# A change to a kernel

A Trainium2 kernel in Tile. Each change is traced through the code before it is run; then its result is given, and at the end why.

## The inputs

From the reference program:

~~~python
kernel_name = 'mk_conv_preact_d4_conv_nhwc128_8b66a7'
~~~

The reference program's inputs, by name, type and shape:

~~~text
x: float32 [4, 128, 128, 128]
L0_conv_w_off: float32 [72, 128]
L0_conv_b_off: float32 [72]
L0_conv_w_def: float32 [128, 128, 3, 3]
L1_conv_W: float32 [9, 128, 128]
L2_conv_Wself: float32 [128, 128]
L2_conv_Wm: float32 [128, 128]
L2_conv_Wk: float32 [128, 128]
L3_conv_norm_g: float32 [128]
L3_conv_norm_b: float32 [128]
L3_conv_left_w: float32 [128, 128]
L3_conv_left_b: float32 [128]
L3_conv_right_w: float32 [128, 128]
L3_conv_right_b: float32 [128]
L3_conv_lgate_w: float32 [128, 128]
L3_conv_lgate_b: float32 [128]
L3_conv_rgate_w: float32 [128, 128]
L3_conv_rgate_b: float32 [128]
L3_conv_ogate_w: float32 [128, 128]
L3_conv_ogate_b: float32 [128]
L3_conv_onorm_g: float32 [128]
L3_conv_onorm_b: float32 [128]
L3_conv_to_out_w: float32 [128, 128]
L3_conv_to_out_b: float32 [128]
~~~

## The kernel

This version passes the check below. Parts that the changes do not touch are left out, as marked.

~~~python
from contextlib import ExitStack
from itertools import chain
import concourse.bass as bass
import concourse.tile as tile
from concourse import mybir
from concourse.masks import make_identity
from concourse._compat import with_exitstack
F32 = mybir.dt.float32
I32 = mybir.dt.int32
BF16 = mybir.dt.bfloat16
AF = mybir.ActivationFunctionType
ALU = mybir.AluOpType
# ... lines 13 to 15 left out
P = 128
B = 4
S = 128
NG = 4
NK = 9
NL = NK * NG
CG = P // NG
GS = 4
NGN = P // GS
PADW = S + 2
# ... lines 26 to 31 left out
RY, RX = 3, 4
SY, SX = RY + 2, RX + 2
NS = SY * SX
LG = 32
LANES = LG * NG
CH = 8
NXB = S // RX
NG_X = NXB // 4
NYB = S // RY + 1
NSPLIT = 3
NPART = 2 * NSPLIT
KROWS = NPART * NG + 1
NLY = 2 * 3 * NG
OW = PADW + 2
# ... lines 46 to 77 left out
def gn_free(nc, c, work, keep, psum, stats, tag):
# ... lines 79 to 90 left out
    wide = work.tile([P, 2, NGN, GS], F32, name="gf_wide")
    nc.vector.tensor_copy(wide[:, 0], mcol.unsqueeze(2).to_broadcast([P, NGN, GS]))
    nc.vector.tensor_copy(wide[:, 1], d.unsqueeze(2).to_broadcast([P, NGN, GS]))
    col = psum.tile([P, 2], F32, name="gn_ps2", tag="gn_ps")
    for i in range(2):
        nc.tensor.matmul(
            col[:, i : i + 1], lhsT=wide[:, i].rearrange("p g r -> p (g r)"),
# ... lines 98 to 102 left out
def gn_part(nc, c, work, keep, psum, stats, tag, at="gn_ps"):
# ... lines 104 to 112 left out
    var_ps = psum.tile([P, 1], F32, name="gn_ps4", tag=at)
    nc.tensor.matmul(var_ps, lhsT=c.gmean, rhs=d, start=True, stop=True)
    var = work.tile([P, 1], F32, name="gp_var")
    nc.vector.tensor_copy(var, var_ps)
    return (mean, *scale_shift(nc, c, keep, mean, var, tag))
def gn_steps(nc, c, work, keep, psum, stats, tag, got):
    n = stats.shape[2]
    mv = work.tile([P, NGN, 2], F32, name="gf_mv")
    for g in range(NGN):
        nc.vector.bn_aggr(mv[:, g, :], stats[:, g, :, :].rearrange("p n s -> p (n s)", n=n))
        if g % 8 == 7:
            yield
    mean_bc = psum.tile([P, NGN], F32, name="gn_ps", tag="gn_ps")
    mcol = work.tile([P, NGN], F32, name="gf_mcol")
    nc.vector.tensor_copy(mcol, mv[:, :, 0])
    yield
    nc.tensor.matmul(mean_bc, lhsT=c.mean, rhs=mcol, start=True, stop=True)
    yield
    d = work.tile([P, NGN], F32, name="gf_d")
    nc.vector.tensor_tensor(d, mcol, mean_bc, ALU.subtract)
    nc.vector.tensor_tensor(d, d, d, ALU.mult)
    nc.vector.tensor_tensor(d, d, mv[:, :, 1], ALU.add)
    wide = work.tile([P, 2, NGN, GS], F32, name="gf_wide")
    nc.vector.tensor_copy(wide[:, 0], mcol.unsqueeze(2).to_broadcast([P, NGN, GS]))
    nc.vector.tensor_copy(wide[:, 1], d.unsqueeze(2).to_broadcast([P, NGN, GS]))
    yield
    col = psum.tile([P, 2], F32, name="gn_ps2", tag="gn_ps")
    for i in range(2):
        nc.tensor.matmul(
            col[:, i : i + 1], lhsT=wide[:, i].rearrange("p g r -> p (g r)"),
            rhs=c.mean[:, 0:1], start=True, stop=True,
        )
    yield
    mvp = work.tile([P, 2], F32, name="gf_mvp")
    nc.vector.tensor_copy(mvp, col)
    yield
    got.extend(scale_shift(nc, c, keep, mvp[:, 0:1], mvp[:, 1:2], tag))
    yield
def deform_layer(tc, c, small, x, w_off, b_off, w_def, x1, tabs, offs, offys):
# ... lines 152 to 158 stand in the diff
        ps_t = ctx.enter_context(tc.tile_pool(name="l0ps_t", bufs=1, space=PSUM))
        ps_v = ctx.enter_context(tc.tile_pool(name="l0ps_v", bufs=2, space=PSUM))
        ps_c = ctx.enter_context(tc.tile_pool(name="l0ps_c", bufs=1, space=PSUM))
        NPY, NPX = RY + 1, RX
        NPH = NPY + NPX
        KS = 3
        keep = ctx.enter_context(tc.tile_pool(name="l0keep", bufs=2))
        one = ctx.enter_context(tc.tile_pool(name="l0one", bufs=1))
        two = ctx.enter_context(tc.tile_pool(name="l0two", bufs=2))
        three = ctx.enter_context(tc.tile_pool(name="l0three", bufs=3))
        woff = wp.tile([P, 2 * NL], F32, name="woff")
        boff = wp.tile([2 * NL, 1], F32, name="boff")
        wdef = wp.tile([P, NK, P], F32, name="wdef")
        wsum = wp.tile([2 * NL, 1], F32, name="wsum")
        ranges = wp.tile([2 * NL, 2, B * S // RO], F32, name="ranges")
        spread = wp.tile([P, NPH, LANES], BF16, name="spread")
        lane_y = wp.tile([LANES, RY], F32, name="lane_y")
        places = [wp.tile([P, KS, RY, OW], BF16, name=f"places_{i}") for i in range(3)]
        wide = wp.tile([2 * NL, RO, OW + 2], F32, name="offwide")
# ... lines 178 to 213 stand in the diff
                    "p g (y x) -> p g y x", x=SX
                )
            downi = one.tile([1, RY, LANES], I32, name="downi", tag="rows")
            nc.gpsimd.memset(downi, 0)
            for i in range(RY):
                nc.gpsimd.iota(
                    lanes(downi[:, i]), pattern=[[0, NG], [-1, SY], [0, SX]], base=1 + i,
                    channel_multiplier=0,
                )
            down = one.tile([1, RY, LANES], F32, name="down", tag="rest")
            nc.gpsimd.tensor_copy(down, downi)
            awayi = two.tile([NG, NPH, LANES], I32, name="awayi", tag="x1c")
            nc.gpsimd.memset(awayi, 64)
            for i in range(NPY):
                nc.gpsimd.iota(
                    lanes(awayi[:, i]), pattern=[[0, NG], [1, SY], [0, SX]], base=-1 - i,
                    channel_multiplier=0,
                )
            for i in range(NPX):
                nc.gpsimd.iota(
                    lanes(awayi[:, NPY + i]), pattern=[[0, NG], [0, SY], [1, SX]], base=-1 - i,
                    channel_multiplier=0,
                )
            away = two.tile([NG, NPH, LANES], F32, name="away", tag="x1c")
            nc.gpsimd.tensor_copy(away, awayi)
            nc.gpsimd.affine_select(
                out=away, in_=away, pattern=[[0, NPH], [1, LANES]], compare_op=ALU.is_ge,
                fill=64.0, base=0, channel_multiplier=-LG,
            )
            nc.gpsimd.affine_select(
                out=away, in_=away, pattern=[[0, NPH], [-1, LANES]], compare_op=ALU.is_ge,
                fill=64.0, base=NS - 1, channel_multiplier=LG,
            )
            picks = one.tile([NG, 3, 4, 32], F32, name="picks", tag="rows")
            for i, sign in enumerate((1.0, -1.0, -1.0)):
                nc.gpsimd.memset(picks[:, i], sign)
            for i in range(2):
                first = 1 + NSPLIT * i
                nc.gpsimd.affine_select(
                    out=picks[:, i], in_=picks[:, i], pattern=[[0, 4], [1, 32]],
                    compare_op=ALU.is_ge, fill=0.0, base=-first, channel_multiplier=-NPART,
                )
                nc.gpsimd.affine_select(
                    out=picks[:, i], in_=picks[:, i], pattern=[[0, 4], [-1, 32]],
                    compare_op=ALU.is_ge, fill=0.0, base=first + NSPLIT - 1,
                    channel_multiplier=NPART,
                )
            nc.gpsimd.affine_select(
                out=picks[:, 2], in_=picks[:, 2], pattern=[[0, 4], [-1, 32]],
                compare_op=ALU.is_ge, fill=0.0, base=0, channel_multiplier=0,
# ... lines 264 to 270 stand in the diff
            for i in range(RY):
                nc.tensor.matmul(
                    lane_ps[:, i : i + 1], lhsT=down[:, i], rhs=c.ones[0:1, 0:1],
                    start=True, stop=True,
                )
            nc.vector.tensor_copy(lane_y, lane_ps)
            picks16 = one.tile([NG, 3, P], BF16, name="picks16", tag="ve")
            nc.vector.tensor_copy(picks16, picks.rearrange("g k q r -> g k (q r)"))
            kinds = three.tile([NG, 3, NPH * LANES], BF16, name="kinds", tag="v")
            flat = away.rearrange("g i l -> g (i l)")
            nc.vector.tensor_scalar(kinds[:, 2], flat, 0.0, None, ALU.is_equal)
            nc.vector.scalar_tensor_tensor(
                kinds[:, 0], flat, -1.0, kinds[:, 2], ALU.is_equal, ALU.subtract
            )
            nc.vector.scalar_tensor_tensor(
                kinds[:, 1], flat, 1.0, kinds[:, 0], ALU.is_equal, ALU.add
            )
            nc.vector.tensor_tensor(kinds[:, 1], kinds[:, 1], kinds[:, 2], ALU.subtract)
            to = spread.rearrange("p i l -> p (i l)")
            n = NPH * LANES // 2
            tp = ps_t.tile([P, KS + 1, 512], F32, name="t_ps")
            for h in range(2):
                at = slice(h * n, (h + 1) * n)
                for i in range(3):
                    nc.tensor.matmul(
                        tp[:, h, 0:n], lhsT=picks16[:, i], rhs=kinds[:, i, at],
                        start=i == 0, stop=i == 2,
                    )
                nc.scalar.copy(to[:, at], tp[:, h, 0:n])
            wsum_ps = ps_g.tile([2 * NL, 1], F32, name="wsum_ps", tag="gn_ps")
            nc.tensor.matmul(wsum_ps, lhsT=woff, rhs=c.ones[:, 0:1], start=True, stop=True)
            nc.vector.tensor_copy(wsum, wsum_ps)
# ... lines 303 to 308 stand in the diff
                    xc = three.tile([P, RC, S], F32, name="xc", tag="v")
                else:
                    xc = one.tile([P, RC, S], F32, name="xin")
                nc.sync.dma_start(xc, x[b, :, r * RC : (r + 1) * RC, :])
                for _ in range(1 if dense else LOAD_STEPS):
                    yield
                for g in range(NGN):
                    nc.vector.bn_stats(stats[:, g, r, :], xc[:, :, g * GS : (g + 1) * GS])
                    if g % 8 == 7:
                        yield
            if not dense:
                look_ahead(b)
            got = []
            yield from gn_steps(nc, c, one, keep, ps_g, stats, "x", got)
            _, s, t = got
            across = ps_g.tile([2 * NL, 2, P], F32, name="st_ps", tag="gn_ps")
            for i, v in enumerate((s, t)):
                diag = one.tile([P, P], F32, name=f"diag_{i}")
                nc.vector.tensor_scalar(diag, c.ident, v, None, ALU.mult)
                nc.tensor.matmul(
                    across[:, i], lhsT=c.ones[:, 0 : 2 * NL], rhs=diag, start=True, stop=True
                )
            yield
            st = keep.tile([2 * NL, 2, P], F32, name="st")
            nc.vector.tensor_copy(st, across)
            koff = keep.tile([2 * NL, S], F32, name="koff")
            nc.vector.tensor_scalar(koff, st[:, 1], wsum, boff, ALU.mult, ALU.add)
            scales[b] = (s, t, st, koff)
            yield
        def prepared(b, y0):
            table = tabs[b]
            xc = one.tile([P, RC, S], F32, name="xin")
            nc.sync.dma_start(xc, x[b, :, y0 : y0 + RC, :])
            for _ in range(3):
                yield
            s, t, st, koff = scales[b]
            for h in range(0, RC, RO):
                if h % (2 * RO) == 0:
                    rows = one.tile([P, NG, CH, CG], F32, name="rows")
                pt = ps_g.tile([P, RO, P], F32, name="img_ps", tag="gn_ps")
                for i in range(RO):
                    nc.tensor.transpose(pt[:, i], xc[:, h + i, :], c.ident)
                yield
                h0 = h % (2 * RO)
                nc.scalar.activation(
                    rows[:, :, h0 : h0 + RO], pt.rearrange("p r (g c) -> p g r c", g=NG),
                    AF.Identity, bias=t, scale=s,
                )
                if h0:
                    ch = (y0 + h) // CH + 1
                    for q in range(RX):
                        src = rows[q:S:RX].rearrange("x g r c -> x (g r) c")
                        for sx, x0 in ((q + 2, 0), (q - 2, 1)):
                            if sx >= 0:
                                nc.sync.dma_start(
                                    table[ch, :, :, sx, x0 : x0 + NXB, :].rearrange(
                                        "g r x c -> x (g r) c"
                                    ),
                                    src,
                                )
                yield
                yield
                po = ps_g.tile([2 * NL, RO, S], F32, name="off_ps", tag="gn_ps")
                nc.tensor.matmul(po, lhsT=woff, rhs=xc[:, h : h + RO, :], start=True, stop=True)
# ... lines 373 to 378 stand in the diff
                )
                nc.gpsimd.tensor_tensor(
                    off, off, koff.unsqueeze(1).to_broadcast([2 * NL, RO, S]), ALU.add
                )
                yield
                n = (b * S + y0 + h) // RO
                def to(i):
                    return parts[:, i].rearrange("p (r c) -> p r c", c=OW)[:, :, 2 : S + 2]
                def high(t, c0):
                    halves = t.rearrange("p r c -> p (r c)").bitcast(BF16)
                    halves = halves.rearrange("p (r c two) -> p r c two", r=RO, two=2)
                    return halves[:, :, c0 : c0 + S, 1]
                rest = one.tile([2 * NL, RO, S], F32, name="rest")
                nc.scalar.copy(to(0), high(wide, 2))
                nc.gpsimd.tensor_tensor(rest, off, high(wide, 2), ALU.subtract)
                r0 = y0 + h + 2
                for kx in range(KS):
                    nc.sync.dma_start(
                        offys[b][:, r0 : r0 + RO, kx, :],
                        wide[2 * NG * kx : 2 * NG * (kx + 1), :, 2 - kx : 2 - kx + OW],
                    )
                nc.vector.tensor_reduce(ranges[:, 0, n : n + 1], off, AX.XY, ALU.max)
                yield
                nc.vector.tensor_reduce(ranges[:, 1, n : n + 1], off, AX.XY, ALU.min)
                nc.scalar.copy(to(1), high(rest, 0))
                nc.gpsimd.tensor_tensor(to(2), rest, high(rest, 0), ALU.subtract)
                yield
                nc.vector.tensor_scalar(
                    parts[:, NSPLIT:], parts[:, 0:NSPLIT], 0.0, None, ALU.max
                )
                nc.sync.dma_start(
                    offs[b].rearrange("(p n) l -> p n l", n=NPART)[:, :, r0 * OW : (r0 + RO) * OW],
# ... lines 411 to 417 stand in the diff
        def shifted(b, first, ky, row, count):
            whole = offs[b]
            return bass.AP(
                whole.tensor, whole.offset + first * WIDE + (row - ky + 2) * OW + 2,
                [[WIDE, NG * NPART], [NG * NPART * WIDE - 1, KS], [1, count]],
            )
        def same_on_lanes(b, g, row):
            whole = offys[b]
            return bass.AP(
                whole.tensor,
                whole.offset + (g * (S + 4) + row + 2) * KS * OW,
                [[0, LG], [(NG * (S + 4) - 1) * KS * OW, KS - 1], [1, RY * KS * OW]],
            )
        def load_places(b, j):
            t = places[(b * NYB + j) % 3]
            y = tent[(b * NYB + j) % 4]
            from_ = [(X0 + KS * NG * NPART * ky, ky) for ky in range(KS)] + [(0, KS - 1)]
            for q, (first, ky) in enumerate(from_):
                nc.sync.dma_start(
                    y[q * LG : (q + 1) * LG, 0 : KS - 1].rearrange("p i r k c -> p i (r k c)"),
                    same_on_lanes(b, q, RY * j),
                )
                nc.sync.dma_start(
                    t[32 * q + 1 : 32 * q + KROWS].rearrange("p k r c -> p k (r c)"),
                    shifted(b, first, ky, RY * j, RY * OW),
                )
            if j + 1 == NYB:
                for q in (KS - 1, KS):
                    first, ky = from_[q]
                    nc.sync.dma_start(
                        last[32 * q + 1 : 32 * q + KROWS].rearrange("p k r c -> p k (r c)"),
                        shifted(b, first, ky, PADW - 1, OW),
                    )
            return t
        def load_pixels(b, j):
            t = pixels[(b * NYB + j) % 3]
            p = 0
            while p < SY:
                ch, r = divmod(CH - 2 + RY * j + p, CH)
                n = min(SY - p, CH - r)
                for g in range(NG):
                    l0 = g * LG + p * SX
                    nc.sync.dma_start(
                        t[l0 : l0 + n * SX].rearrange("l x c -> l (x c)"),
                        tabs[b][ch, g, r : r + n].rearrange("r s x c -> (r s) (x c)"),
                    )
                p += n
            return t
        def spread_offsets(src, rows, taps):
            tp = ps_t.tile([P, KS + 1, 512], F32, name="t_ps")
            ph0 = 0 if rows == RY else RY
            for i in range(NPX):
                cs = slice(i, OW, RX)
                for q in (*taps, KS):
                    at = slice(32 * q, 32 * q + KROWS)
                    to = tp[0:LANES, q, 0 : rows * OW].rearrange("p (r c) -> p r c", c=OW)
                    if q < KS:
                        nc.tensor.matmul(
                            to[:, :, cs], lhsT=spread[at, NPY + i, :], rhs=src[at, :, cs],
                            start=True, stop=True,
                        )
                    elif i < rows:
                        nc.tensor.matmul(
                            to[:, i], lhsT=spread[at, ph0 + i, :], rhs=src[at, i],
                            start=True, stop=True,
                        )
            return tp
        def across(n, r):
            t = tent[n % 4][:, 0 : KS - 1, r].rearrange("p k x c -> p k (x c)")
            nc.scalar.activation(t, t, AF.Abs, bias=lane_y[:, r : r + 1])
        def lowered(n):
            t = tent[n % 4][:, 0 : KS - 1]
# ... lines 490 to 496 stand in the diff
                nc.vector.tensor_tensor(loaded, loaded, tx[:, 0 : KS - 1], ALU.mult)
            nc.vector.tensor_tensor(
                m, ty[:, 0:n].rearrange("p (r c) -> p r c", c=OW), tx[:, KS - 1], ALU.mult
            )
        def sample(m, pix, i, rows):
            n = rows * RX
            vp = ps_v.tile([P, 4 * n + 2 * rows], F32, name="v_ps")
            for h in range(5 if i + 1 == NG_X else 4):
                xb = 4 * i + h
                w = RX if xb < NXB else 2
                for g in range(NG):
                    at = slice(g * LG, g * LG + NS)
                    nc.tensor.matmul(
                        vp[g * CG : (g + 1) * CG, h * n : h * n + rows * w].rearrange(
                            "p (k c) -> p k c", c=w
                        ),
                        lhsT=pix[at, xb, :], rhs=m[at, :, RX * xb : RX * xb + w],
                        start=True, stop=True,
                    )
            return vp
        def keep_samples(vp, v, i, rows):
            n = rows * RX
            c0 = 4 * RX * i
            nc.scalar.copy(
                v[:, :, c0 : c0 + 4 * RX].rearrange("p k (h c) -> p k h c", c=RX),
                vp[:, 0 : 4 * n].rearrange("p (h k c) -> p k h c", h=4, c=RX),
            )
            if i + 1 == NG_X:
                nc.scalar.copy(
                    v[:, :, S:], vp[:, 4 * n :].rearrange("p (k c) -> p k c", c=2)
                )
        chunk = {}
        to_count = []
        def finish(b, y0, y1, pc, xr, stats):
            y = y0
            while y < y1:
                r = y % RC
                if r == 0:
                    chunk[b] = two.tile([P, RC, S], F32, name="x1c")
                n = min(RC - r, y1 - y)
                nc.vector.scalar_tensor_tensor(
                    chunk[b][:, r : r + n, :], pc[:, y - y0 : y - y0 + n, :], 0.0,
                    xr[:, y - y0 : y - y0 + n, :], ALU.max, ALU.add,
                )
                y += n
                if y % RC == 0:
                    to_count.extend(
                        (stats[:, g, y // RC - 1, :], chunk[b][:, :, g * GS : (g + 1) * GS])
                        for g in range(NGN)
                    )
                    nc.sync.dma_start(x1[b, :, y - RC : y, :], chunk[b])
        def count(n):
            for _ in range(min(n, len(to_count))):
# ... lines 550 to 556 stand in the diff
            for m, ((ky, at, v, k0, r0, r1), kx) in enumerate(todo):
                if m >= first and (m - first) % each == 0:
                    yield
                nc.tensor.matmul(
                    pc[:, at : at + r1 - r0, :], lhsT=wdef[:, 3 * ky + kx, :],
                    rhs=v[:, k0 // KS, r0:r1, kx, kx : kx + S],
                    start=m == 0, stop=m + 1 == len(todo),
                )
            yield
            finish(b, y0, y1, pc, xr, stats)
        def terms_of(j, before, now):
            if j == 0:
                return 0, 1, [(2, 0, now, 6, 2, 3), (1, 0, now, 3, 1, 2), (0, 0, now, 0, 0, 1)]
            return RY * j - 2, RY * j + 1, [
                (0, 0, before, 0, 1, 3), (1, 0, before, 3, 2, 3),
                (0, 2, now, 0, 0, 1), (2, 0, now, 6, 0, 3), (1, 1, now, 3, 0, 2),
            ]
        blocks = [(b, j) for b in range(B) for j in range(NYB)]
        norms = [None] * B
        ready = [0] * B
        given = [0] * B
        beside = {"now": None, "ahead": None, "norms": [], "count": 1, "row": (0, 0)}
        def x1_norm(b, stats):
            got = []
            yield from gn_steps(nc, c, one, small, ps_g, stats, f"x1_{b}", got)
            norms[b] = got[1:]
        def next_job():
            b, row = beside["row"]
            nb = next((i for i in range(b, B) if given[i] < S), B)
            lead = (nb - b) * S + (given[nb] if nb < B else 0) - row
            if beside["count"] <= min(nb, B - 1) or (lead > 20 and beside["count"] == b + 1 < B):
                beside["count"] += 1
                return counted(beside["count"] - 1, False)
            if nb < B:
                given[nb] += RC
                return prepared(nb, given[nb] - RC)
            return None
        def look_ahead(b):
            job = next_job()
            if job is not None:
                next(job)
            beside["ahead"] = job
        def step(b, row):
            beside["row"] = (b, row)
            if beside["now"] is None:
                if beside["norms"]:
                    beside["now"] = beside["norms"].pop(0)
                else:
                    beside["now"] = beside["ahead"] or next_job()
                    beside["ahead"] = None
                if beside["now"] is None:
                    return False
            try:
                next(beside["now"])
            except StopIteration:
                beside["now"] = None
            return True
        def need(b, row):
            while ready[b] <= min(row, S - 1):
                step(b, row)
        rows_in = {}
        def spread_row(n, kx):
            return spread_offsets(rows_in[n][:, kx], RY, range(KS))
        def multiply(n, kx, tp):
            t = tent[n % 4][:, :, :, kx]
            tents(tp, t[:, KS - 1], t[:, 0 : KS - 1], RY)
        def load_row(n):
            if n < len(blocks):
                b, j = blocks[n]
                need(b, RY * j + 3)
                rows_in[n] = load_places(b, j)
        order = {getattr(mybir.EngineType, e) for e in ("PE", "Activation", "DVE", "Pool", "SP")}
        ctx.enter_context(tc.manual_schedule(engines=order))
        nc.scalar.dma_start(woff[:, NLY:], w_off[:, NLY:])
        nc.scalar.dma_start(boff[NLY:], b_off[:, NLY:].rearrange("o n -> n o"))
        for kx in range(KS):
            at = slice(2 * NG * kx, 2 * NG * (kx + 1))
            nc.scalar.dma_start(
                woff[:, at].rearrange("p (i g) -> p i g", g=NG),
                w_off[:, 0:NLY].rearrange("p (i k g) -> p i k g", k=KS, g=NG)[:, :, kx],
            )
            nc.scalar.dma_start(
                boff[at],
                b_off[:, 0:NLY].rearrange("o (i k g) -> i k g o", k=KS, g=NG)[:, kx],
            )
        nc.scalar.dma_start(wdef, w_def)
# ... lines 643 to 649 stand in the diff
            if i == 10:
                next(beside["now"])
        for n in range(3):
            load_row(n)
        pixel_tiles = {n: load_pixels(*blocks[n]) for n in range(2)}
        for n in range(2):
            for r in range(RY):
                across(n, r)
            lowered(n)
        for kx in range(KS):
            multiply(0, kx, spread_row(0, kx))
        vps, before, convs, stats = None, None, iter(()), None
        for n, (b, j) in enumerate(blocks):
            pix = pixel_tiles.pop(n)
            m = tent[n % 4].rearrange("p k r x c -> p (k r x) c")
            more = n + 1 < len(blocks)
            end = j + 1 == NYB
            if end:
                me = one.tile([LANES, KS, 1, OW], F32, name="me")
            v = three.tile([P, KS, RY, KS, PADW], F32, name="v")
            vk = v.rearrange("p k r x c -> p (k r x) c")
            for i in range(NG_X):
                if i == 2:
                    load_row(n + 3)
                    if n + 2 < len(blocks):
                        pixel_tiles[n + 2] = load_pixels(*blocks[n + 2])
                kx = i // 2
                batch = more and i in (0, 2, 4)
                if batch:
                    tp = spread_row(n + 1, kx)
                if vps is not None:
                    keep_samples(*vps)
                if i % 2 == 0:
                    next(convs, None)
                    next(convs, None)
                vps = sample(m, pix, i, NK * RY), vk, i, NK * RY
                if batch:
                    multiply(n + 1, kx, tp)
                if n + 2 < len(blocks) and i > 4:
# ... lines 689 to 691 left out
                if end and i in (3, 5, 7):
                    kx = (i - 3) // 2
                    tents(spread_offsets(last[:, kx], 1, (KS - 1,)), me[:, kx], None, 1)
                count(6)
                for _ in range(2 if ready[b] < min(S, RY * j + 29) else 1):
                    step(b, RY * j + 2)
# ... lines 698 to 706 left out
            else:
                keep_samples(*vps)
                vps = None
                ve = one.tile([P, 1, 1, KS, PADW], F32, name="ve")
                vek = ve.rearrange("p k r x c -> p (k r x) c")
                for i in range(NG_X):
                    keep_samples(sample(me[:, :, 0], pix, i, KS), vek, i, KS)
# ... lines 714 to 721 left out
        ends = wp.tile([2 * NL, 2], F32, name="ends")
        nc.vector.tensor_reduce(ends[:, 0:1], ranges[:, 0], AX.X, ALU.max)
        nc.vector.tensor_reduce(ends[:, 1:2], ranges[:, 1], AX.X, ALU.min)
        most = wp.tile([2 * NL, 1], F32, name="most")
# ... lines 726 to 732 left out
        row = wp.tile([1, 1], F32, name="most_row")
        nc.vector.tensor_reduce(row, most_ps, AX.X, ALU.max)
        nc.vector.tensor_scalar(row, row, 1.0, None, ALU.is_gt)
        far = small.tile([1, 1], I32, name="far")
        nc.vector.tensor_copy(far, row)
# ... lines 738 to 742 left out
def deform_general(tc, c, norms, x, w_off, b_off, w_def, x1, imgs):
    nc = tc.nc
    RC = 16
    RB = 4
    YB = 8
    with ExitStack() as ctx:
        wp = ctx.enter_context(tc.tile_pool(name="l0w", bufs=1))
        keep = ctx.enter_context(tc.tile_pool(name="l0keep", bufs=2))
        one = ctx.enter_context(tc.tile_pool(name="l0one", bufs=1))
        two = ctx.enter_context(tc.tile_pool(name="l0two", bufs=2))
        three = ctx.enter_context(tc.tile_pool(name="l0three", bufs=3))
# ... lines 754 to 758 left out
        woff = wp.tile([P, 2 * NL], F32, name="woff")
        nc.scalar.dma_start(woff, w_off)
        wdef = wp.tile([P, NK, P], F32, name="wdef")
        nc.scalar.dma_start(wdef, w_def)
        base = wp.tile([P, 2, 3, 3, NG], F32, name="base")
        basei = wp.tile([P, 2, 3, 3, NG], I32, name="basei")
# ... lines 765 to 772 left out
        boff = wp.tile([P, 2 * NL], F32, name="boff")
        nc.scalar.dma_start(boff, b_off.partition_broadcast(P))
        nc.vector.tensor_tensor(base, base, boff, ALU.add)
        rowi = wp.tile([P, S], I32, name="rowi")
        nc.gpsimd.iota(rowi, pattern=[[1, S]], base=0, channel_multiplier=0)
        row = wp.tile([P, S], F32, name="row")
        nc.vector.tensor_copy(row, rowi)
        groupi = wp.tile([P, NK, NG], I32, name="groupi")
# ... lines 781 to 783 left out
        group = wp.tile([P, NK, NG], F32, name="group")
# ... lines 785 to 788 left out
        wsum = wp.tile([P, 2 * NL], F32, name="wsum")
        nc.vector.tensor_copy(wsum, wsum_ps)
        rim = wp.tile([104, 5, 3 * 2 * CG], F32, name="rim")
        nc.vector.memset(rim, 0.0)
        for img in imgs:
            edge = img.rearrange("(p r x) e -> p r (x e)", p=104, r=5)
            nc.scalar.dma_start(edge[:, :, 0 : 2 * CG], rim[:, :, 0 : 2 * CG])
            nc.scalar.dma_start(edge[:, :, (PADW * 2 - 3) * 2 * CG :], rim)
        def norm_and_table(b):
            stats = one.tile([P, NGN, S // RC, 6], F32, name="stats0")
            for r in range(S // RC):
# ... lines 800 to 803 left out
                yield
            _, s, t = gn_free(nc, c, one, keep, ps_g, stats, "x")
# ... lines 806 to 808 left out
            yield
            table = imgs[b].rearrange("(y x) (k e) -> x y k e", x=PADW, k=2)
            def block():
                return three.tile([P, YB, NG, 2, CG], F32, name="pair")
            def put(tile_, y, n):
                src = tile_[:, 0:n].rearrange("p y g k e -> p (y g) (k e)")
                rows = slice(y * NG, (y + n) * NG)
                nc.sync.dma_start(table[1 : S + 1, rows, 0, :], src)
                nc.scalar.dma_start(table[0:S, rows, 1, :], src)
            now = block()
            nc.vector.memset(now[:, 0, :, 0, :], 0.0)
            for y0 in range(0, S, YB):
                xr = two.tile([P, YB, S], F32, name="xrows")
                nc.sync.dma_start(xr, x[b, :, y0 : y0 + YB, :])
# ... lines 823 to 826 left out
                for h in range(0, YB, 4):
                    pt = ps_i.tile([P, 4, NG, CG], F32, name="img_ps")
                    for i in range(4):
                        nc.tensor.transpose(
                            pt[:, i].rearrange("p g e -> p (g e)"), xr[:, h + i, :], c.ident
# ... lines 832 to 845 left out
                yield
            put(now, S, 2)
            yield
        def samples(b, y0, s, koff, xr):
            po = ps_o.tile([P, RB, 2 * NL], F32, name="off_ps", tag="off_ps")
            for i in range(RB):
                nc.tensor.matmul(po[:, i, :], lhsT=xr[:, i, :], rhs=woff, start=True, stop=True)
# ... lines 853 to 857 left out
            nc.vector.tensor_tensor(
                p[:, :, 0, :], p[:, :, 0, :],
                row[:, y0 : y0 + RB].unsqueeze(2).to_broadcast([P, RB, NL]), ALU.add,
# ... lines 861 to 872 left out
            at = two.tile([P, RB, NL], F32, name="at")
# ... lines 874 to 890 left out
        for b in range(B):
            ahead = norm_and_table(b + 1) if b + 1 < B else iter(())
            s, koff = got[b]
            stats = one.tile([P, NGN, S // RC, 6], F32, name="stats1")
            for y0 in range(0, S, RB):
                xr = three.tile([P, RB, S], F32, name="xres")
                nc.sync.dma_start(xr, x[b, :, y0 : y0 + RB, :])
                idx, wt = samples(b, y0, s, koff, xr)
                if y0 % RC == 0:
                    x1c = two.tile([P, RC, S], F32, name="x1c")
                pc = ps_c.tile([P, RB, S], F32, name="conv_ps")
                for i in range(RB):
                    gt = three.tile([P, NL, 4 * CG], F32, name="gather")
# ... lines 904 to 908 left out
                    corners = gt.rearrange("p l (k e) -> p (l k) e", e=CG)
                    weights = wt[:, i].rearrange("p l a b -> p (l a b)")
                    nc.vector.tensor_tensor(
                        corners, corners, weights.unsqueeze(2).to_broadcast([P, NL * 4, CG]), ALU.mult
                    )
                    nc.vector.tensor_tensor(
                        gt[:, :, 0 : 2 * CG], gt[:, :, 0 : 2 * CG], gt[:, :, 2 * CG : 4 * CG], ALU.add
                    )
                    val = two.tile([P, NK, NG * CG], F32, name="val")
                    nc.vector.tensor_tensor(
                        val.rearrange("p k (g e) -> p (k g) e", g=NG),
                        gt[:, :, 0:CG], gt[:, :, CG : 2 * CG], ALU.add,
# ... lines 921 to 932 left out
                r0 = y0 % RC
                nc.vector.scalar_tensor_tensor(
                    x1c[:, r0 : r0 + RB, :].rearrange("p h w -> p (h w)"),
                    pc.rearrange("p h w -> p (h w)"), 0.0,
                    xr.rearrange("p h w -> p (h w)"), ALU.max, ALU.add,
                )
                if r0 + RB == RC:
                    for g in range(NGN):
                        nc.vector.bn_stats(
                            stats[:, g, y0 // RC, :], x1c[:, :, g * GS : (g + 1) * GS]
                        )
                    nc.sync.dma_start(x1[b, :, y0 + RB - RC : y0 + RB, :], x1c)
# ... lines 945 to 947 left out
            for to, v in zip(norms[b], gn_free(nc, c, one, keep, ps_g, stats, "x1")[1:]):
# ... lines 949 to 951 left out
def scan_layer(tc, c, small, x1, w, norms, x2T, later):
    nc = tc.nc
    RB = 4
    N = COUNT[0]
    WP = N + 5
    CH = 16
    NCH = S // CH
# ... lines 959 to 961 left out
    with ExitStack() as ctx:
        wp = ctx.enter_context(tc.tile_pool(name="l1w", bufs=1))
        two = ctx.enter_context(tc.tile_pool(name="l1two", bufs=2))
        three = ctx.enter_context(tc.tile_pool(name="l1three", bufs=3))
# ... lines 966 to 969 left out
        stats = wp.tile([P, 2, B, CH, 6], F32, name="stats2")
        parts_of = wp.tile([P, B, NCH, 2], F32, name="parts2")
        wt = wp.tile([P, TAPS, P], F32, name="wconv")
        nc.scalar.dma_start(wt, w.rearrange("k i o -> i k o"))
        taps = wt.rearrange("i (a r) o -> i r a o", r=PHASES)
        less2 = wp.tile([P, PHASES, P], F32, name="less2")
        nc.vector.tensor_scalar(less2, taps[:, 2], -1.0, None, ALU.mult)
        both = {}
        for name, one, other in (
            ("w01", taps[:, 0], taps[:, 1]), ("w12", taps[:, 1], taps[:, 2]),
        ):
            both[name] = wp.tile([P, PHASES, P], F32, name=name)
            nc.vector.tensor_tensor(both[name], one, other, ALU.add)
        both["w012"] = wp.tile([P, PHASES, P], F32, name="w012")
        nc.vector.tensor_tensor(both["w012"], both["w01"], taps[:, 2], ALU.add)
        add, less = ALU.add, ALU.subtract
        carry = [wp.tile([P, 2 * PHASES, B, WP], F32, name=f"carry_{i}") for i in range(2)]
# ... lines 987 to 1012 left out
        def product(to, terms):
            n = to.shape[2]
            todo = [(wgt[:, a], src, at + a) for wgt, src, at in terms for a in range(PHASES)]
            for i, (wgt, src, at) in enumerate(todo):
                nc.tensor.matmul(
                    to, lhsT=wgt, rhs=src[:, :, at : at + n],
# ... lines 1019 to 1024 left out
        def summed(ch, i):
            if ch < 0:
                return
            now = stats[:, ch % 2]
            if i < B:
                nc.vector.bn_aggr(parts_of[:, i, ch], now[:, i].rearrange("p n s -> p (n s)"))
            to = sum_w[:, :, ch * CH : (ch + 1) * CH]
# ... lines 1032 to 1041 left out
        for y in range(S):
# ... lines 1043 to 1067 left out
            def kept_sum(to, one, other):
                if y + 1 < S:
                    nc.vector.tensor_tensor(kept(new, to, N), kept(new, one, N), kept(new, other, N), add)
# ... lines 1071 to 1111 left out
            to_count.extend(
                (stats[:, y // CH % 2, b, y % CH, :], x2c[:, b, i]) for b in range(B)
# ... lines 1114 to 1117 left out
            summed(y // CH - 1, y % CH)
# ... lines 1119 to 1130 left out
        away = wp.tile([P, B, NCH], F32, name="away2")
# ... lines 1132 to 1139 left out
def weave(*parts):
    done = [0] * len(parts)
    out = []
    for _ in range(sum(map(len, parts))):
        n = min(
            (i for i in range(len(parts)) if done[i] < len(parts[i])),
            key=lambda i: (2 * done[i] + 1) / len(parts[i]),
        )
        out.append(parts[n][done[n]])
# ... lines 1149 to 1194 left out
        at = slice(512 * part, min(512 * (part + 1), WCAT))
# ... lines 1196 to 1202 left out
def message_and_triangle(tc, c, x2T, x3d, gates, counted, w, out):
# ... lines 1204 to 1214 left out
    with ExitStack() as ctx:
        wp = ctx.enter_context(tc.tile_pool(name="l3w", bufs=1))
# ... lines 1217 to 1219 left out
        one = ctx.enter_context(tc.tile_pool(name="l3one", bufs=1))
        two = ctx.enter_context(tc.tile_pool(name="l3two", bufs=2))
        three = ctx.enter_context(tc.tile_pool(name="l3three", bufs=3))
        four = ctx.enter_context(tc.tile_pool(name="l3four", bufs=4))
        five = ctx.enter_context(tc.tile_pool(name="l3five", bufs=5))
# ... lines 1225 to 1256 left out
        normed = [wp.tile([P, JB, P], F32, name=f"normed_{i}") for i in range(2)]
# ... lines 1258 to 1260 left out
        def prelude(b):
# ... lines 1262 to 1280 left out
            def sums():
                s2, t2 = v["s"], v["t"]
                v["ws"] = one.tile([P, P], F32, name="ws")
# ... lines 1284 to 1286 left out
                msg = one.tile([P, 2, S], F32, name="msg")
# ... lines 1288 to 1295 left out
            def messages():
                z = v["z"] = one.tile([P, 2, S], F32, name="z")
                nc.vector.tensor_copy(z, v["ps"])
                v["zs"] = one.tile([P, 1], F32, name="zs")
                nc.vector.tensor_reduce(v["zs"], z.rearrange("p a s -> p (a s)"), AX.X, ALU.add)
                sx = one.tile([P, 1], F32, name="sx")
                nc.vector.tensor_reduce(sx, sum_w[:, b], AX.X, ALU.add)
                v["ps"] = small_ps([P, 1], "sum_ps")
                nc.tensor.matmul(v["ps"], lhsT=v["ws"], rhs=sx, start=True, stop=True)
# ... lines 1305 to 1324 left out
        def sums_of(b):
# ... lines 1326 to 1361 left out
            def means():
                _, _, less, lessb, squares = got[b]
                kept_columns(b, 0)
                e = part["e"] = one.tile([P, 1], F32, name="e3")
# ... lines 1366 to 1368 left out
                lg = part["lg"] = one.tile([P, 1], F32, name="lg3")
                nc.vector.tensor_copy(lg, pg)
            def variances():
                _, _, less, lessb, squares = got[b]
                d = one.tile([P, 1], F32, name="d3")
# ... lines 1374 to 1378 left out
                var = part["var"] = one.tile([P, 1], F32, name="var3")
# ... lines 1380 to 1394 left out
        def factors(stats, name):
            sm = one.tile([P, JG], F32, name="f_sum")
            nc.vector.tensor_tensor(sm, stats[:, :, 1], stats[:, :, 4], ALU.add)
            df = one.tile([P, JG], F32, name="f_dif")
            nc.vector.tensor_tensor(df, stats[:, :, 1], stats[:, :, 4], ALU.subtract)
            nc.vector.tensor_tensor(df, df, df, ALU.mult)
            v = one.tile([P, JG], F32, name="f_var")
# ... lines 1402 to 1536 left out
        def given(b):
# ... lines 1538 to 1543 left out
            def load_x3(k):
                xr = five.tile([P, JB, S], F32, name="x3cols")
                nc.sync.dma_start(xr, x3d[b, :, k * JB : (k + 1) * JB, :])
                pend[k] += (xr,)
# ... lines 1548 to 1569 left out
            def put(k):
                a, xr = pend[k]
                po = ps_g.tile([P, JB, P], F32, name="out_ps", tag="ps_g")
                for j in range(JB):
                    nc.tensor.matmul(
                        po[:, j], lhsT=xr[:, j], rhs=c.ident, is_transpose=True,
# ... lines 1576 to 1578 left out
                if k % 4:
                    nc.scalar.copy(xr, po)
                else:
                    nc.vector.tensor_copy(xr, po)
                pend[k] = xr
# ... lines 1584 to 1615 left out
        held = []
        for b in range(B):
# ... lines 1618 to 1636 left out
            parts = given(b)
            kept = NG_J // 2 if b + 1 < B else NG_J
            run(weave(list(chain(*parts[:kept])), ahead[2 * FIRST :]))
            held = list(chain(*parts[kept:]))
@with_exitstack
def tile_preact_convs(ctx: ExitStack, tc: tile.TileContext, x, w_off, b_off, w_def, w_conv,
                      wself_T, wm_T, wk_T, *rest):
    nc = tc.nc
    *w3, out = rest
    cpool = ctx.enter_context(tc.tile_pool(name="consts", bufs=1))
    small = ctx.enter_context(tc.tile_pool(name="small", bufs=1))
    dram = ctx.enter_context(tc.tile_pool(name="dram", bufs=1, space=DRAM))
    c = make_consts(nc, cpool)
    imgs = [
        dram.tile([PADW * NG * PADW, 4 * CG], F32, name=f"img_{b}") for b in range(B)
    ]
    tabs = [dram.tile([S // CH + 2, NG, CH, SX, NXB + 1, CG], F32, name=f"tab_{b}") for b in range(B)]
    offs = [
        dram.tile([(2 * NL - NLY) * NPART, (S + 4) * OW], BF16, name=f"off_{b}") for b in range(B)
    ]
    offys = [dram.tile([2 * NG, S + 4, 3, OW], F32, name=f"offy_{b}") for b in range(B)]
# ... lines 1658 to 1661 left out
    norms, far = deform_layer(tc, c, small, x, w_off, b_off, w_def, x1, tabs, offs, offys)
    with tc.If(nc.values_load(far, min_val=0, max_val=1) > 0):
# ... lines 1664 to 1704 left out
~~~

## The check

Each version is built for the chip and then run in the instruction-level simulator with its race detector on. The run must end, and the outputs must be finite and agree with the reference within bounds. A version can fail by a data race, a semaphore race, a deadlock, NaN or inf, wrong values, a read of memory that it has not written, or a refusal by the build. The simulator fills memory that was never written with NaN and refuses most reads of bytes that still belong to an earlier tile. Tile gives a tile its slot at its first write; tiles of one tag take their slots in the order in which the code first writes them, while other ready work may be reordered; a deadlock over slots is found when the kernel is built. The race detector takes semaphore waits and drains, with what follows from them, as order. Queue order serves between TensorE's matmuls and transposes, except in the row-tile case below; on another engine it does not order a compute instruction's write after an earlier compute instruction's read, whatever the distance. It also counts as data races, when nothing orders them, two engines on one PSUM bank and 32-partition quadrant, reads included; two matmuls from different row tiles of one tiling mode into one bank and quadrant; and two Pool instructions in which different Q7 cores both read or both write the same 16 partitions, the cores being counted from each operand's start partition. A wait on an engine's compute instruction covers its earlier compute instructions. Most reads of SBUF or PSUM bytes last written under another tensor's name are refused, padding included.

## Change 1, to the kernel above

~~~diff
--- before.py
+++ after.py
@@ -152,7 +152,7 @@
     nc = tc.nc
     RC = 16
     RO = 4
-    LOAD_STEPS = 3
+    LOAD_STEPS = 8
     with ExitStack() as ctx:
         wp = ctx.enter_context(tc.tile_pool(name="l0w", bufs=1))
         ps_g = ctx.enter_context(tc.tile_pool(name="l0ps_g", bufs=1, space=PSUM))
@@ -178,36 +178,26 @@
         tent = [wp.tile([LANES, KS, RY, KS, OW], F32, name=f"tent_{i}") for i in range(4)]
         last = wp.tile([P, 3, 1, OW], BF16, name="places_last")
         pixels = [wp.tile([P, NXB + 1, CG], F32, name=f"pixels_{i}") for i in range(3)]
-        parts = wp.tile([2 * NL, NPART, RO * OW], BF16, name="parts")
-        def rims():
-            zero = two.tile([P, 2 * SX * P], F32, name="zero", tag="x1c")
-            nc.vector.memset(zero, 0.0)
-            zoff = zero[0 : 2 * NL - NLY, 0 : NPART * OW].bitcast(BF16)
-            zoff = zoff.rearrange("p (n l) -> p n l", n=NPART)
-            row = (NXB + 1) * CG
-            for b in range(B):
-                for ch, r0, n in ((0, CH - 2, 2), (S // CH + 1, 0, 1)):
-                    for g in range(NG):
-                        nc.scalar.dma_start(
-                            tabs[b][ch, g, r0 : r0 + n].rearrange("r s x c -> (r s) (x c)"),
-                            zero[0 : n * SX, 0:row],
-                        )
-                for xb, s0, s1 in ((0, 0, 2), (NXB, 2, SX)):
-                    for sx in range(s0, s1):
-                        nc.scalar.dma_start(
-                            tabs[b][1 : S // CH + 1, :, :, sx, xb, :].rearrange(
-                                "h g r c -> (h g r) c"
-                            ),
-                            zero[0:S, 0:P].rearrange("p (i c) -> p i c", c=CG),
-                        )
-                rows_ = offs[b].rearrange("(p n) l -> p n l", n=NPART)
-                nc.scalar.dma_start(rows_[:, :, 0 : 2 * OW], zoff)
-                nc.scalar.dma_start(rows_[:, :, (S + 2) * OW :], zoff)
-                for r0 in (0, S + 2):
-                    nc.scalar.dma_start(
-                        offys[b][:, r0 : r0 + 2].rearrange("p r k c -> p (r k c)"),
-                        zero[0 : 2 * NG, 0 : 2 * KS * OW],
-                    )
+        halves = [wp.tile([2 * NL, NPART, RO * OW], BF16, name=f"parts_{i}") for i in range(2)]
+        def rims(b):
+            zero = one.tile([P, KS * OW], F32, name="zero", tag="rest")
+            nc.gpsimd.memset(zero, 0.0)
+            zoff = zero[0:96].bitcast(BF16).rearrange("p (n l) -> p n l", n=KS)
+            for ch, r0, n in ((0, CH - 2, 2), (S // CH + 1, 0, 1)):
+                for g in range(NG):
+                    edge = tabs[b][ch, g, r0 : r0 + n].rearrange("r s x c -> (r s x c)")
+                    yield edge.rearrange("(p l) -> p l", p=16 * n), zero[0 : 16 * n]
+            for xb, s0, s1 in ((0, 0, 2), (NXB, 2, SX)):
+                for sx in range(s0, s1):
+                    yield (
+                        tabs[b][1 : S // CH + 1, :, :, sx, xb, :].rearrange("h g r c -> (h g r) c"),
+                        zero[0:S, 0:P].rearrange("p (i c) -> p i c", c=CG),
+                    )
+            rows_ = offs[b].rearrange("(p n) l -> p n l", n=KS)
+            yield rows_[:, :, 0 : 2 * OW], zoff
+            yield rows_[:, :, (S + 2) * OW :], zoff
+            for r0 in (0, S + 2):
+                yield offys[b][:, r0 : r0 + 2].rearrange("p r k c -> p r (k c)"), zero[0 : 4 * NG]
         def tables():
             def lanes(t):
                 return t.rearrange("p (g s) -> p g s", s=LG)[:, :, 0:NS].rearrange(
@@ -264,7 +254,7 @@
             )
             for t in (*places, last):
                 nc.gpsimd.memset(t, 1.0)
-            for t in (wide, parts):
+            for t in (wide, *halves):
                 nc.gpsimd.memset(t, 0.0)
             yield
             lane_ps = ps_g.tile([LANES, RY], F32, name="lane_ps", tag="gn_ps")
@@ -303,6 +293,10 @@
             yield
         scales = {}
         def counted(b, dense):
+            if not dense:
+                for out, src in rims(b):
+                    nc.sync.dma_start(out, src)
+                    yield
             stats = one.tile([P, NGN, S // RC, 6], F32, name="stats0")
             for r in range(S // RC):
                 if dense:
@@ -373,6 +367,7 @@
                 if h + RO == RC:
                     look_ahead(b)
                 yield
+                parts = halves[h // RO % 2]
                 off = wide[:, :, 2 : S + 2]
                 nc.vector.tensor_tensor(
                     off, po, st[:, 0].unsqueeze(1).to_broadcast([2 * NL, RO, S]), ALU.mult
@@ -411,7 +406,6 @@
                     parts[NLY:],
                 )
                 ready[b] = y0 + h + RO
-                yield
                 yield
         WIDE = (S + 4) * OW
         X0 = (2 * NL - NLY - NL) * NPART
@@ -490,7 +484,7 @@
             nc.vector.tensor_scalar(t, t, 1.0, 0.0, ALU.subtract, ALU.min)
         def tents(tp, m, loaded, rows):
             n = rows * OW
-            ty = two.tile([LANES, RY * OW], F32, name="ty")
+            ty = one.tile([LANES, RY * OW], F32, name="ty")
             nc.scalar.copy(ty[:, 0:n], tp[0:LANES, KS, 0:n])
             tx = tp[0:LANES, 0:KS, 0:n].rearrange("p k (r c) -> p k r c", c=OW)
             if loaded is not None:
@@ -550,7 +544,7 @@
                 nc.vector.bn_stats(*to_count.pop(0))
         def convolved(b, y0, y1, terms, stats, first, each):
             n = y1 - y0
-            xr = one.tile([P, RY, S], F32, name="xres")
+            xr = two.tile([P, RY, S], F32, name="xres")
             nc.sync.dma_start(xr[:, 0:n], x[b, :, y0:y1, :])
             pc = ps_c.tile([P, RY, S], F32, name="conv_ps")
             todo = [(term, kx) for term in terms for kx in range(3)]
@@ -643,7 +637,8 @@
         beside["now"] = next_job()
         building = tables()
         next(building)
-        rims()
+        for out, src in rims(0):
+            nc.scalar.dma_start(out, src)
         for i, _ in enumerate(counted(0, True)):
             if i == 5:
                 next(building)
~~~

### Trace

1. The diff, hunk by hunk.
 - `LOAD_STEPS` 3 → 8: more yields after each load in `counted(b, False)`.
 - `parts` becomes two tiles, `halves[0..1]`. `rims()` becomes a generator `rims(b)`. Its `zero` moves from pool `two`, tag `x1c`, memset on VectorE, to pool `one`, tag `rest`, [128, 396] F32, memset on Pool. Several access patterns change.
 - The memset list in `tables` covers `*halves`.
 - `counted(b, False)` first issues the DMAs of `rims(b)` on sync, with a yield after each.
 - `prepared` picks `parts = halves[h // RO % 2]`, and one trailing yield is dropped.
 - `ty` moves from `two` to `one`; `xres` moves from `one` to `two`.
 - At the start, only `rims(0)` is issued, on the scalar queue.

2. Shapes of the new rims.
 - A table row is SX*(NXB+1)*CG = 6*33*32 = 6336 elements, and 6336/16 = 396 = KS*OW. So `"(p l) -> p l", p=16 * n` meets `zero[0 : 16 * n]` for n = 2 (32 partitions) and n = 1 (16).
 - `zero[0:96].bitcast(BF16)` is [96, 792], or [96, 3, 264]. `offs[b]` has 48*6 = 288 rows, so n=3 gives 96 by 3, and both slices are 2*OW = 264 wide.
 - For `offys`, [8, 2, 396] faces [16, 396], both 6336 elements. The kept column edges already pair [512, 32] with [128, 4, 32], so a copy with equal counts and different shapes is accepted here.
 - The rims cover what they covered before: 8 table edges, 2 + 4 column strips, 2 `offs` and 2 `offys` pieces, 18 DMAs per image.

3. Space. `halves` adds 6*528*2 = 6336 bytes per partition, `xres` adds 1536, `ty` saves 1584, and `zero` (1584) fits in the 2048-byte slot of `rest`. Net growth is about 6.3 KB. The total cannot be formed, since lines of pools and tiles are left out.

4. Start-up on tag `rest`. Who holds the only slot (`one` has `bufs=1`) when `rims(0)` runs?
 - `next(building)` has written `down`, tagged `rest`, with `nc.gpsimd.tensor_copy(down, downi)`. Its readers are the `lane_ps` matmuls after the first yield of `tables`, traced at `i == 5`.
 - So `nc.gpsimd.memset(zero, 0.0)` waits for those matmuls, and the scalar DMAs wait for the memset.
 - Do the matmuls need anything behind that memset on Pool, or behind those DMAs on the Activation queue? They read `down` (Pool, earlier) and `c.ones`. All the table iotas, selects and memsets precede the yield. The loop up to `i == 5` issues sync loads and `bn_stats`. No edge leads back, so this one only delays.

5. The next holder is `rest` of `prepared(0, 0)`. All 18 DMAs of `rims(0)` are already traced on the scalar queue ahead of it, and they depend only on the memset. `zero` is released and `rest` gets the slot at h = 0, 4, 8, 12.

6. When does `counted(1, False)` first run? `beside["now"] = next_job()` at the start: count = 1, nb = 0, lead = 0, so it is `prepared(0, 0)` and `given[0]` = 16.
 - At its h = 12, `if h + RO == RC: look_ahead(b)` calls `next_job()`. Lead is 16 minus a small row, not above 20, so the job is `prepared(0, 16)` and `given[0]` = 32.
 - At h = 12 of `prepared(0, 16)`, lead is 32 - row. If row is below 12, the test `lead > 20 and beside["count"] == b + 1` holds and `counted(1, False)` is taken; otherwise a later `prepared(0, ..)` takes it.
 - At the latest, in `prepared(0, 112)`, nb = 1 and `beside["count"] <= min(nb, B - 1)` holds. In every case it is taken by `look_ahead` inside some `prepared(0, y)`: each such job fills `beside["ahead"]`, and `step` takes that before calling `next_job()`.

7. What does `look_ahead` trace? `next(job)` runs `counted(1, False)` to its first yield. Before the change that was a load. Now it enters `for out, src in rims(b)`, so it traces the Pool memset of a new `zero` (tag `rest`), then the first `nc.sync.dma_start(out, src)`, then yields. The other 17 reads of `zero` are not yet traced.

8. Does the surrounding `prepared` still need tag `rest`? Yes. After `look_ahead(b)` the same h = 12 goes on to `rest = one.tile([2 * NL, RO, S], F32, name="rest")`, written by `nc.gpsimd.tensor_tensor(rest, off, high(wide, 2), ALU.subtract)`. The order of first writes on the tag is `zero` of image 1, then this `rest`. With one slot, `rest` must wait until every reader of `zero` is done, the 17 later DMAs included.

9. Can those 17 DMAs go ahead of the waiting work? `step` advances only `beside["now"]`, which stays `prepared` until it ends. The ahead job resumes after that.
 - So sync's trace order is: first rim DMA, the three `offys` DMAs, the `offs` DMA from `parts[NLY:]`, then rim DMAs 2 to 18.
 - The schedule is manual: `order` names PE, Activation, DVE, Pool and SP, and `tc.manual_schedule(engines=order)` is entered before this code. SP therefore issues in trace order.
 - The `offs` DMA reads `parts`, which needs `nc.scalar.copy(to(1), high(rest, 0))`, `to(2)` from `rest`, and the `max` into `parts[:, NSPLIT:]`. All of these need `rest`.

10. The ring: `rest` write (Pool) ← release of `zero` ← rim DMAs 2–18 on SP ← `offs` DMA earlier on SP ← `parts` ← `rest`. Could another slot break it? Pool `one` has one buffer per tag, and `name="rest"` without a tag shares the tag that `down` and `zero` name. No edge depends on timing.

11. Remaining places.
 - `halves` alternate by h // 4 % 2 (0, 1, 0, 1), and both are memset in `tables`.
 - `to` and the `offs` DMA use the same local `parts`.
 - `ty` with one buffer is written by `nc.scalar.copy` and consumed within each `tents` call.
 - `xres` with two buffers only loosens waits.
 - Rim DRAM writes for image b precede its `prepared` jobs, and their regions are disjoint from the interior ones except as before.

12. Weighing. The slot cycle on tag `rest` is certain on every schedule that keeps SP's trace order, and it appears when slots are assigned at build. A space refusal is possible from about 6 KB of growth but cannot be shown. The forecast is a deadlock over the slot that `zero` and `rest` share, found when the kernel is built.

Verdict before the run: it deadlocks (chance of passing: 5 in 100).

### Result

The version deadlocked.

~~~text
DeadlockException: Deadlock detected!
Tile rest_1477 (needed by I-1479, InstTensorTensor from kernel.py::388) is waiting for a slot of tag 'rest' (without tag= or offset=, a tile's tag is its name) of pool 'l0one' (bufs=1); all of that tag's slots are held by zero_1418.
Tile v_ps_1528 (needed by I-1529, InstMatmult from kernel.py::503) is waiting for a slot of tag 'v_ps' (without tag= or offset=, a tile's tag is its name) of pool 'l0ps_v' (bufs=2); all of that tag's slots are held by v_ps_1456, v_ps_1488.
If the tiles on a line above must be live at the same time, raise bufs= for their tag or give some of them another tag.
  line 1696, in kernel: with _tile.TileContext(nc) as tc:
~~~

## Trying a fix

Steps 7 to 10 found it: rest_1477, written by the subtract at kernel.py::388, waits for the one slot held by zero_1418; v_ps_1528 is stuck behind it. The repair must keep `look_ahead` from opening `zero` inside `prepared`; a leading yield does so without more space.

~~~diff
--- before.py
+++ after.py
@@ -295,4 +295,5 @@
         def counted(b, dense):
             if not dense:
+                yield
                 for out, src in rims(b):
                     nc.sync.dma_start(out, src)
~~~

`look_ahead` now stops before the memset of `zero`. The memset and all 18 DMAs are traced once `counted` is `beside["now"]`, when no `prepared` is half done, so every reader precedes the next `rest`. No tile grows. The rims still precede the image's loads, since `need` drives its `prepared` jobs after `counted`. The remaining risks are the roughly 6.3 KB of growth that the change already brought, and a later fault in the left-out lines. Chance of passing: 87 in 100.

The patched version passed the check.

The run confirms that the ring is gone and, with the same tiles, that the space suffices; the patched version was not run on a chip. The patch cures the fault and keeps the 18 rim DMAs of each image after the first spread. It gives up the early start: `look_ahead` now traces nothing of a `counted(b, False)` job. "The repair must keep" is too strong: a tag of its own for `zero` would also break the ring, for another slot of at least 1584 bytes per partition; that version was not run.

## Why change 1 failed

The rule is that a one-slot tag passes on only when every use of its holder is done, so no such use may wait, through a queue or otherwise, for work that needs the next tile. It comes from `bufs=1`, slots going by first write, and SP in `order`. Before the change `zero` used another pool, its DMAs were traced in one unbroken call, and a job's first step traced only a load. `rims(0)` keeps the unbroken loop.

On a chip. The build stops while the instructions are being ordered, so no program exists and nothing reaches a chip.

The trace in hindsight. Steps 7 to 10 decided it, and they hold. The recounts hold too: 6*33*32 = 6336, 6336/16 = 396, 8 + 6 + 2 + 2 = 18 DMAs, net growth 6336 + 1536 - 1584 = 6288 bytes. Step 3 could not form the space total because of left-out lines; the patched version, with the same tiles, settles that it fits. Step 6 left open which `prepared` meets the fault first, and the message does not say. The trace did not foresee the `v_ps` line, likely a consequence: the `keep_samples` copies sit on the Activation queue behind `nc.scalar.copy(to(1), high(rest, 0))`. No second fault showed.

To carry over. When a generator that is advanced one step ahead takes the last free slot of a tag, check that no later use of that tile waits, through a queue or otherwise, for work of the code that advanced it that needs the same slot. Where the engines' order is fixed by hand, a use traced later on the same queue as such work does wait for it.
